# Raw Bass kernel for a four-layer conditioned residual stack: modulated attention, GRU scan and two depthwise causal convolutions, with hand-counted semaphores

A Trainium2 kernel in raw Bass, reviewed for correctness before it was run.

## The reference

~~~python
import numpy as np
import jax
import jax.numpy as jnp
def _softmax(x, axis=-1):
    return jax.nn.softmax(x, axis=axis)
def _gelu(x):
    return jax.nn.gelu(x, approximate=True)
def _silu(x):
    return jax.nn.silu(x)
def _sigmoid(x):
    return jax.nn.sigmoid(x)
def _layernorm(x, axis=-1, eps=1e-05):
    m = jnp.mean(x, axis=axis, keepdims=True)
    v = jnp.var(x, axis=axis, keepdims=True)
    return (x - m) / jnp.sqrt(v + eps)
def _scatter_add(tgt, idx, src, axis=0):
    return tgt.at[idx].add(src)
def _segment_sum(src, seg, n):
    return jax.ops.segment_sum(src, seg, n)
kernel_name = 'mk_cond_resid_d4_seqx_r4_20ee24'
def setup_inputs(seed: int=0):
    np.random.seed(seed)
    _w = jnp.asarray
    def _rec_inputs():
        import jax
        import jax.numpy as jnp
        _rk = jax.random.key(seed)
        x = -0.0003929 + 0.9999 * jax.random.normal(jax.random.fold_in(_rk, 1), (4, 512, 512), jnp.float32)
        _lenS = 512 - jax.random.randint(jax.random.fold_in(_rk, 7), (4,), 0, max(1, 512 // 4) + 1, jnp.int32)
        _lenS2 = 512 - jax.random.randint(jax.random.fold_in(_rk, 8), (4,), 0, max(1, 512 // 4) + 1, jnp.int32)
        cond_2048 = 0.00782532 + 1.00527 * jax.random.normal(jax.random.fold_in(_rk, 11), (4, 512), jnp.float32)
        return (x, cond_2048)
    x, cond_2048 = _rec_inputs()
    def _L0_cond_setup():
        import jax, jax.numpy as jnp
        import numpy as np
        HEADS = 16
        EPS = 1e-06
        def _rms_norm(x, g):
            xf = x.astype(jnp.float32)
            y = xf * jax.lax.rsqrt(jnp.mean(xf * xf, axis=-1, keepdims=True) + EPS)
            return y.astype(x.dtype) * g
        key = jax.random.key(seed)
        ks = jax.random.split(key, 6)
        b, n, dim, emb_dim = (4, 512, 512, 512)
        d_head = dim // HEADS
        return {'x': jax.random.normal(ks[0], (b, n, dim), jnp.float32), 'emb': jax.random.normal(ks[1], (b, 1, emb_dim), jnp.float32), 'W_emb': jax.random.normal(ks[2], (emb_dim, 2 * dim), jnp.float32) * emb_dim ** (-0.5), 'b_emb': jnp.zeros((2 * dim,), jnp.float32), 'g_norm': jnp.ones((dim,), jnp.float32), 'W_qkv': jax.random.normal(ks[3], (dim, 3 * dim), jnp.float32) * dim ** (-0.5), 'g_q': jnp.ones((d_head,), jnp.float32), 'g_k': jnp.ones((d_head,), jnp.float32), 'W_out': jax.random.normal(ks[4], (dim, dim), jnp.float32) * dim ** (-0.5)}
    _L0_cond_all = _L0_cond_setup()
    _L0_cond_in = {k: v for k, v in _L0_cond_all.items() if k in ('W_emb', 'b_emb', 'g_norm', 'W_qkv', 'g_q', 'g_k', 'W_out')}
    del _L0_cond_all
    def _L1_cond_setup():
        import jax, jax.numpy as jnp
        import numpy as np
        B, T, D = (16, 128, 512)
        key = jax.random.key(seed)
        k0, k1, k2, k3 = jax.random.split(key, 4)
        scale = 1.0 / np.sqrt(D)
        return {'initial_state': jax.random.normal(k0, (B, D), jnp.float32), 'inputs': jax.random.normal(k1, (B, T, D), jnp.float32), 'W_ih': jax.random.normal(k2, (D, 3 * D), jnp.float32) * scale, 'W_hh': jax.random.normal(k3, (D, 3 * D), jnp.float32) * scale, 'b_ih': jnp.zeros((3 * D,), jnp.float32), 'b_hh': jnp.zeros((3 * D,), jnp.float32)}
    _L1_cond_all = _L1_cond_setup()
    _L1_cond_in = {k: v for k, v in _L1_cond_all.items() if k in ('W_ih', 'W_hh', 'b_ih', 'b_hh')}
    del _L1_cond_all
    def _L2_cond_setup():
        import jax, jax.numpy as jnp
        import numpy as np
        key = jax.random.key(seed)
        k1, k2 = jax.random.split(key)
        B, T, C, K = (4, 1024, 512, 4)
        x = jax.random.normal(k1, (B, T, C), dtype=jnp.float32)
        w = jax.random.normal(k2, (K, 1, C), dtype=jnp.float32) * 0.1
        return {'x': x, 'w': w}
    _L2_cond_all = _L2_cond_setup()
    _L2_cond_in = {k: v for k, v in _L2_cond_all.items() if k in ()}
    del _L2_cond_all
    def _L3_cond_setup():
        import jax, jax.numpy as jnp
        import numpy as np
        key = jax.random.key(seed)
        k1, k2, k3 = jax.random.split(key, 3)
        B, L, D, K = (4, 1024, 512, 4)
        x = jax.random.normal(k1, (B, L, D), dtype=jnp.float32)
        w = jax.random.normal(k2, (K, 1, D), dtype=jnp.float32) * 0.1
        b = jax.random.normal(k3, (D,), dtype=jnp.float32) * 0.1
        return {'x': x, 'w': w, 'b': b}
    _L3_cond_all = _L3_cond_setup()
    _L3_cond_in = {k: v for k, v in _L3_cond_all.items() if k in ('b',)}
    del _L3_cond_all
    return {'x': x, 'cond_2048': cond_2048, 'L0_cond_W_emb': _L0_cond_in['W_emb'], 'L0_cond_b_emb': _L0_cond_in['b_emb'], 'L0_cond_g_norm': _L0_cond_in['g_norm'], 'L0_cond_W_qkv': _L0_cond_in['W_qkv'], 'L0_cond_g_q': _L0_cond_in['g_q'], 'L0_cond_g_k': _L0_cond_in['g_k'], 'L0_cond_W_out': _L0_cond_in['W_out'], 'L1_cond_W_ih': _L1_cond_in['W_ih'], 'L1_cond_W_hh': _L1_cond_in['W_hh'], 'L1_cond_b_ih': _L1_cond_in['b_ih'], 'L1_cond_b_hh': _L1_cond_in['b_hh'], 'L3_cond_b': _L3_cond_in['b']}
def reference(x, cond_2048, L0_cond_W_emb, L0_cond_b_emb, L0_cond_g_norm, L0_cond_W_qkv, L0_cond_g_q, L0_cond_g_k, L0_cond_W_out, L1_cond_W_ih, L1_cond_W_hh, L1_cond_b_ih, L1_cond_b_hh, L3_cond_b):
    import jax
    import jax.numpy as jnp
    def _L0_cond_ref(x, emb, W_emb, b_emb, g_norm, W_qkv, g_q, g_k, W_out):
        import jax, jax.numpy as jnp
        import numpy as np
        HEADS = 16
        EPS = 1e-06
        def _rms_norm(x, g):
            xf = x.astype(jnp.float32)
            y = xf * jax.lax.rsqrt(jnp.mean(xf * xf, axis=-1, keepdims=True) + EPS)
            return y.astype(x.dtype) * g
        b, n, dim = x.shape
        h = HEADS
        d = dim // h
        scale_shift = emb @ W_emb + b_emb
        scale, shift = jnp.split(scale_shift, 2, axis=-1)
        xn = _rms_norm(x, g_norm) * (1.0 + scale) + shift
        qkv = xn @ W_qkv
        qkv = qkv.reshape(b, n, 3, h, d)
        q, k, v = jnp.moveaxis(qkv, 2, 0)
        q = jnp.swapaxes(q, 1, 2)
        k = jnp.swapaxes(k, 1, 2)
        v = jnp.swapaxes(v, 1, 2)
        q = _rms_norm(q, g_q)
        k = _rms_norm(k, g_k)
        logits = jnp.einsum('bhqd,bhkd->bhqk', q, k) * d ** (-0.5)
        attn = jax.nn.softmax(logits, axis=-1)
        o = jnp.einsum('bhqk,bhkd->bhqd', attn, v)
        o = jnp.swapaxes(o, 1, 2).reshape(b, n, dim)
        return o + o @ W_out
    def _L1_cond_ref(initial_state, inputs, W_ih, W_hh, b_ih, b_hh):
        import jax, jax.numpy as jnp
        import numpy as np
        B, T, D = (16, 128, 512)
        def cell(h, x):
            gi = x @ W_ih + b_ih
            gh = h @ W_hh + b_hh
            i_r, i_z, i_n = jnp.split(gi, 3, axis=-1)
            h_r, h_z, h_n = jnp.split(gh, 3, axis=-1)
            r = jax.nn.sigmoid(i_r + h_r)
            z = jax.nn.sigmoid(i_z + h_z)
            n = jnp.tanh(i_n + r * h_n)
            h_new = (1.0 - z) * n + z * h
            return (h_new, h_new)
        xs = jnp.swapaxes(inputs, 0, 1)
        _, hs = jax.lax.scan(cell, initial_state, xs)
        return jnp.swapaxes(hs, 0, 1)
    def _L2_cond_ref(x, w):
        import jax, jax.numpy as jnp
        import numpy as np
        K = w.shape[0]
        C = x.shape[-1]
        y = jax.lax.conv_general_dilated(x, w, window_strides=(1,), padding=[(K - 1, 0)], dimension_numbers=('NHC', 'HIO', 'NHC'), feature_group_count=C)
        return y
    def _L3_cond_ref(x, w, b):
        import jax, jax.numpy as jnp
        import numpy as np
        K = w.shape[0]
        D = x.shape[-1]
        y = jax.lax.conv_general_dilated(x, w, window_strides=(1,), padding=[(K - 1, 0)], feature_group_count=D, dimension_numbers=('NWC', 'WIO', 'NWC'))
        return y + b
    x = x + _L0_cond_ref(x, cond_2048[:, None, :], L0_cond_W_emb, L0_cond_b_emb, L0_cond_g_norm, L0_cond_W_qkv, L0_cond_g_q, L0_cond_g_k, L0_cond_W_out)
    x = x + _L1_cond_ref(cond_2048, x, L1_cond_W_ih, L1_cond_W_hh, L1_cond_b_ih, L1_cond_b_hh)
    x = x + _L2_cond_ref(x, cond_2048[:, None, :])
    x = x + _L3_cond_ref(x, cond_2048[:, None, :], L3_cond_b)
    return x
_drawn_inputs = setup_inputs
def setup_inputs(seed=0):
    import zlib
    import numpy as np
    out = dict(_drawn_inputs(seed))
    spreads = {'L0_cond_b_emb': (0.0, 0.1),
     'L0_cond_g_norm': (1.0, 0.2),
     'L0_cond_g_q': (1.0, 0.6),
     'L0_cond_g_k': (1.0, 0.6),
     'L1_cond_b_ih': (0.0, 0.329),
     'L1_cond_b_hh': (0.0, 0.53)}
    factors = {'L3_cond_b': 8.0}
    for name, (base, spread) in spreads.items():
        noise = np.random.default_rng([zlib.crc32(name.encode()), seed]).standard_normal(out[name].shape)
        drawn = base * np.exp(spread * noise) if base else spread * noise
        out[name] = jnp.asarray(drawn.astype(out[name].dtype))
    for name, factor in factors.items():
        out[name] = (out[name] * factor).astype(out[name].dtype)
    return out
~~~

## The kernel

A first version; none has passed the check yet.

The kernel keeps the whole activation in SBUF as `seq`, with features split as (g j) over partitions and chunk c, and runs all four layers on it. Attention runs one batch per loop trip through per-engine `Queue` objects that turn named dependencies into semaphore counts. The GRU input projection is precomputed into `gi`. The recurrence then uses 32x32 Vector transposes and two `tensor_tensor_scan` instructions per half, while GpSimd follows two time steps behind with both convolutions. A last block transposes the result back and stores it by DMA.

~~~python
import concourse.bass as bass
from concourse import mybir
from contextlib import ExitStack
F32 = mybir.dt.float32
ALU = mybir.AluOpType
ACT = mybir.ActivationFunctionType
AX = mybir.AxisListType
B, T, D, HEADS = 4, 512, 512, 16
P = 128
C = D // P
NG = 4
DH = D // HEADS
TAPS = B
PAD = TAPS - 1
TP = T + PAD
TB = T // P
NI = C * B
EPS = 1e-6
R_COND, R_GN, R_B3, R_BES, R_BEH, R_BI, R_BH, R_GQ, R_GK = 0, 4, 5, 6, 7, 8, 11, 14, 15
class Queue:
    def __init__(self, sem, unit=1):
        self.sem, self.unit, self.items, self.at = sem, unit, [], {}
    def add(self, name, waits, fn):
        assert name not in self.at, name
        self.items.append((name, waits, fn))
        self.at[name] = len(self.items)
    def run(self, eng, passes, apart=None):
        eng.sem_inc(self.sem, len(self.items) * self.unit)
        with eng.Fori(0, passes) as it:
            passed = {}
            for name, waits, fn in self.items:
                for w in waits:
                    q, other, before = w if len(w) == 3 else (*w, False)
                    n, total = q.at[other], len(q.items)
                    if before:
                        n -= total
                    if passed.get(id(q), -total) >= n:
                        continue
                    passed[id(q)] = n
                    eng.wait_ge(q.sem, (it * total + (total + n)) * q.unit)
                    if apart is not None:
                        eng.sem_inc(apart, 1)
                fn(eng, it).then_inc(self.sem, self.unit)
def regroup(src, dst):
    return (src.rearrange("p (g c j) -> p c g j", g=NG, c=C), dst.rearrange("p (c g j) -> p c g j", g=NG, c=C))
def load_rows(eng, dst, src, sem):
    rows = src.rearrange("(g c j) n -> g j c n", g=NG, c=C)
    for g in range(NG):
        eng.dma_start(dst[32 * g:32 * g + 32], rows[g]).then_inc(sem, 16)
def build(nc, x, cond, W_emb, b_emb, g_norm, W_qkv, g_q, g_k, W_out, W_ih, W_hh, b_ih, b_hh, b3, out):
    with ExitStack() as ctx:
        def sb(name, shape):
            return ctx.enter_context(nc.sbuf_tensor(name, shape, F32))
        def sem(name):
            return ctx.enter_context(nc.semaphore(name))
        bank = [ctx.enter_context(nc.psum_tensor(f"bank{i}", [P, 512], F32)) for i in range(8)]
        whh = sb("whh", [P, C, 3 * D])
        seq = sb("seq", [P, NI, TP])
        ident = sb("ident", [P, P])
        vecT = sb("vecT", [P, C, 32])
        bias_g = sb("bias_g", [P, 3, C])
        tap = sb("tap", [P, TAPS, NI, 2])
        b3x = sb("b3x", [P, NI, 2])
        arena = sb("arena", [P, 48 * T])
        arena2 = sb("arena2", [P, NI * TP])
        gi = arena[:].rearrange("p (t i) -> p t i", i=48)
        seq2 = arena2[:].rearrange("p (i t) -> p i t", i=NI)
        wih = arena2[:, 0:C * 3 * D].rearrange("p (c n) -> p c n", c=C)
        at = [0]
        def take(n):
            at[0] += n
            assert at[0] <= 48 * T
            return arena[:, at[0] - n:at[0]]
        wqkv = take(C * 3 * D).rearrange("p (c n) -> p c n", c=C)
        wout = take(C * D).rearrange("p (c n) -> p c n", c=C)
        x_nat = take(TB * D).rearrange("p (t n) -> p t n", t=TB)
        xp = take(TB * D).rearrange("p (t n) -> p t n", t=TB)
        xnT = take(C * T).rearrange("p (c t) -> p c t", c=C)
        v_nat = take(TB * D).rearrange("p (t n) -> p t n", t=TB)
        oT = take(C * T).rearrange("p (c t) -> p c t", c=C)
        kT = take(2 * T).rearrange("p (a t) -> p a t", a=2)
        qm = take(2 * NG * T).rearrange("p (a g t) -> p a g t", a=2, g=NG)
        qn = take(T)
        sqb = take(T)
        wemb = arena2[:, 0:C * 2 * D].rearrange("p (c n) -> p c n", c=C)
        stage = oT[:, 0, 0:P]
        rnb = sb("rnb", [P, T])
        pT = arena2[:, 0:NG * TB * T].rearrange("p (g b n) -> p g b n", g=NG, b=TB)
        NP = 8
        prob = sb("prob", [P, NP, T])
        small = sb("small", [P, 64])
        mn, sm, ri = small[:, 0:8], small[:, 8:16], small[:, 16:24]
        ssx, lnx, rsx = small[:, 24:28], small[:, 28:32], small[:, 32:36]
        cur = small[:, 36:44].rearrange("p (s c) -> p s c", s=2)
        eps = small[:, 44:45]
        maskn = small[:, 45:49]
        modT = sb("modT", [P, 2, C, B])
        ones = sb("ones", [P, P])
        s_const = sem("s_const")
        s_id = sem("s_id")
        s_wl = sem("s_wl")
        s_vec = sem("s_vec")
        s_emb = sem("s_emb")
        s_mod = sem("s_mod")
        s_modT = sem("s_modT")
        s_wkv = sem("s_wkv")
        s_wout = sem("s_wout")
        n_vec = 4 * 11 + 2 * NG
        with nc.Block() as block:
            @block.sync
            def _(e):
                e.wait_ge(s_const, 1)
                for g in range(NG):
                    cols = slice(128 * g, 128 * g + 128)
                    e.dma_start(stage[32 * g:32 * g + B, :], cond[:, cols]).then_inc(s_vec, 16)
                    rows = [(R_GN, g_norm[cols]), (R_B3, b3[cols]), (R_BES, b_emb[cols]),
                            (R_BEH, b_emb[D + 128 * g:D + 128 * g + 128])]
                    rows += [(R_BI + q, b_ih[q * D + 128 * g:q * D + 128 * g + 128]) for q in range(3)]
                    rows += [(R_BH + q, b_hh[q * D + 128 * g:q * D + 128 * g + 128]) for q in range(3)]
                    for r, v in rows:
                        e.dma_start(stage[32 * g + r:32 * g + r + 1, :],
                                    v.rearrange("(a n) -> a n", a=1)).then_inc(s_vec, 16)
                    for r, v in ((R_GQ, g_q), (R_GK, g_k)):
                        e.dma_start(stage[32 * g + r:32 * g + r + 1, 0:DH],
                                    v.rearrange("(a n) -> a n", a=1)).then_inc(s_vec, 16)
            @block.scalar
            def _(e):
                load_rows(e, wemb, W_emb, s_emb)
                load_rows(e, whh[:], W_qkv, s_wkv)
                load_rows(e, x_nat, W_out, s_wout)
                e.wait_ge(s_wkv, NG * 16)
                for i in range(3 * C):
                    if i % 2 == 0:
                        a, b = regroup(whh[:, i // 3, i % 3 * D:i % 3 * D + D], wqkv[:, i // 3, i % 3 * D:i % 3 * D + D])
                        e.activation(b, a, ACT.Copy)
            @block.gpsimd
            def _(e):
                e.memset(ident[:], 0.0).then_inc(s_id, 1)
                e.wait_ge(s_id, 1)
                e.affine_select(out=ident[:], in_=ident[:], compare_op=ALU.not_equal, fill=1.0, base=0,
                                pattern=[[-1, P]], channel_multiplier=1).then_inc(s_id, 1)
                e.memset(seq[:, :, 0:PAD], 0.0).then_inc(s_id, 1)
            @block.vector
            def _(e):
                e.memset(stage, 0.0).then_inc(s_const, 1)
                e.memset(bank[0][:], 0.0).then_inc(s_const, 1)
                e.memset(ones[:], 0.0).then_inc(s_const, 1)
                e.memset(maskn, 0.0).then_inc(s_const, 1)
                e.memset(eps, EPS).then_inc(s_const, 1)
                e.wait_ge(s_const, 5)
                for g in range(NG):
                    q = slice(32 * g, 32 * g + 32)
                    e.memset(ones[q, q], 1.0).then_inc(s_const, 1)
                    e.memset(maskn[q, g:g + 1], -float(DH) ** -0.5).then_inc(s_const, 1)
                e.wait_ge(s_vec, n_vec * 16 // 1)
                e.transpose(vecT[:], stage.rearrange("p (c i) -> p c i", c=C)).then_inc(s_mod, 1)
                e.wait_ge(s_mod, 1)
                for q in range(2):
                    e.tensor_tensor(bias_g[:, q, :], vecT[:, :, R_BI + q], vecT[:, :, R_BH + q],
                                    ALU.add).then_inc(s_mod, 1)
                e.tensor_copy(bias_g[:, 2, :], vecT[:, :, R_BI + 2]).then_inc(s_mod, 1)
                for h in range(2):
                    for b in range(B):
                        for s in range(2):
                            i = (h * B + b) * 2
                            e.tensor_copy(tap[:, :, i:i + 2, s],
                                          vecT[:, 2 * h:2 * h + 2, 0:TAPS].rearrange("p c k -> p k c"))
                            e.tensor_copy(b3x[:, i:i + 2, s], vecT[:, 2 * h:2 * h + 2, R_B3]).then_inc(s_mod, 1)
                e.wait_ge(s_wkv, NG * 16)
                for i in range(3 * C):
                    if i % 2:
                        a, b = regroup(whh[:, i // 3, i % 3 * D:i % 3 * D + D], wqkv[:, i // 3, i % 3 * D:i % 3 * D + D])
                        e.tensor_copy(b, a)
                e.wait_ge(s_wout, NG * 16)
                for k in range(C):
                    a, b = regroup(x_nat[:, k, :], wout[:, k, :])
                    e.tensor_copy(b, a)
                e.wait_ge(s_modT, 1)
                sT = xp[:, 0, 0:256].rearrange("p (q c i) -> p q c i", q=2, c=C)
                e.transpose(sT, bank[0][:, 0:256].rearrange("p (q c i) -> p q c i", q=2, c=C)).then_inc(s_modT, 1)
                e.wait_ge(s_modT, 2)
                for c in range(C):
                    e.tensor_scalar(modT[:, 0, c, :], sT[:, 0, c, 0:B], vecT[:, c, R_BES:R_BES + 1], 1.0,
                                    ALU.add, ALU.add).then_inc(s_modT, 1)
                    e.tensor_scalar(modT[:, 1, c, :], sT[:, 1, c, 0:B], vecT[:, c, R_BEH:R_BEH + 1], None,
                                    ALU.add).then_inc(s_modT, 1)
                e.wait_ge(s_modT, 2 + 2 * C)
                for c in range(C):
                    e.tensor_scalar(modT[:, 0, c, :], modT[:, 0, c, :], vecT[:, c, R_GN:R_GN + 1], None,
                                    ALU.mult).then_inc(s_modT, 1)
            @block.tensor
            def _(e):
                e.wait_ge(s_emb, NG * 16)
                e.wait_ge(s_const, 2)
                e.wait_ge(s_mod, 1)
                wv = wemb.rearrange("p c (q G n) -> p c q G n", q=2, G=NG)
                for k in range(C):
                    for G in range(NG):
                        last = e.matmul(bank[0][32 * G:32 * G + B, 0:256], vecT[:, k, 0:B], wv[:, k, :, G, :],
                                        start=k == 0, stop=k == C - 1)
                last.then_inc(s_modT, 1)
        qs_, qa, qv, qg, qp = (Queue(sem("l0_load"), 16), Queue(sem("l0_act")), Queue(sem("l0_dve")),
                               Queue(sem("l0_pool")), Queue(sem("l0_pe")))
        xv = x.rearrange("b (t p) n -> b p t n", p=P)
        qs_.add("x", [(qa, "xp3", True)],
                lambda e, b: e.dma_start(x_nat, xv[bass.ds(b, 1)].rearrange("a p t n -> p (a t) n")))
        def halves(view, b):
            return view
        seq5 = seq[:].rearrange("p (h b c) t -> p h b c t", h=2, b=B)
        def seq_at(c, b):
            return seq5[:, c // 2, bass.ds(b, 1), c % 2, PAD:TP]
        for t in range(TB):
            qa.add(f"sq{t}", [(qs_, "x"), (qp, "ks3", True)] + [(qa, f"sq{t - 1}")] * (t > 0),
                   lambda e, b, t=t: e.activation(sqb, x_nat[:, t, :], ACT.Square, accum_out=ssx[:, t:t + 1]))
        def group(e, t):
            a, b = regroup(x_nat[:, t, :], xp[:, t, :])
            return e.activation(b, a, ACT.Copy)
        for t in range(TB):
            qa.add(f"xp{t}", [(qg, "o23", True)], lambda e, b, t=t: group(e, t))
        qa.add("lnx", [(qa, "sq3")], lambda e, b: e.activation(lnx, ssx, ACT.Ln, bias=eps, scale=1.0 / D))
        qa.add("rsx", [(qa, "lnx")], lambda e, b: e.activation(rsx, lnx, ACT.Exp, scale=-0.5))
        qv.add("cur", [], lambda e, b: e.tensor_copy(cur, modT[:].rearrange("p s c b -> p (s c) b")[:, :, bass.ds(b, 1)]
                                                    .rearrange("p (s c) b -> p s (c b)", s=2)))
        for t in range(TB):
            qv.add(f"xn{t}", [(qa, "rsx"), (qp, "tx3")],
                   lambda e, b, t=t: e.tensor_scalar(xp[:, t, :], xp[:, t, :], rsx[:, t:t + 1], None, ALU.mult))
        def transposes(e, dst, src, c):
            for t in range(TB):
                last = e.transpose(dst[:, 128 * t:128 * t + 128],
                                   src[:, t, 128 * c:128 * c + 128], ident[:])
            return last
        for c in range(C):
            qp.add(f"tx{c}", [(qa, "xp3"), (qv, "o13", True)],
                   lambda e, b, c=c: transposes(e, bank[c], xp, c))
            qa.add(f"xr{c}", [(qp, f"tx{c}")],
                   lambda e, b, c=c: e.activation(seq_at(c, b), bank[c][:].rearrange("p (a t) -> p a t", a=1), ACT.Copy))
        for c in range(C):
            qp.add(f"tn{c}", [(qv, "xn3")], lambda e, b, c=c: transposes(e, bank[4 + c], xp, c))
            qv.add(f"xt{c}", [(qp, f"tn{c}"), (qp, "k3", True), (qv, "cur")],
                   lambda e, b, c=c: e.tensor_scalar(xnT[:, c, :], bank[4 + c][:], cur[:, 0, c:c + 1],
                                                     cur[:, 1, c:c + 1], ALU.mult, ALU.add))
        def vproj(e, b, t):
            for k in range(C):
                last = e.matmul(bank[t][:], xnT[:, k, 128 * t:128 * t + 128], wqkv[:, k, 2 * D:3 * D],
                                start=k == 0, stop=k == C - 1)
            return last
        for t in range(TB):
            qp.add(f"v{t}", [(qv, "xt3"), (qa, f"xr{t}")], lambda e, b, t=t: vproj(e, b, t))
            qa.add(f"ve{t}", [(qp, f"v{t}"), (qp, "pv3", True)],
                   lambda e, b, t=t: e.activation(v_nat[:, t, :], bank[t][:], ACT.Copy))
        QK, SS, OB = 5, 6, 7
        wq = wqkv.rearrange("p k (s c n) -> p k s c n", s=3, c=C)
        def proj(e, b, s, c):
            for k in range(C):
                last = e.matmul(bank[QK][:], wq[:, k, s, c], xnT[:, k, :], start=k == 0, stop=k == C - 1)
            return last
        def norm_start(s, c):
            n = "qk"[s]
            prior = (qv, "xt3") if (s, c) == (0, 0) else (qv, f"qn{c}" if s else f"kn{c - 1}")
            qp.add(f"{n}{c}", [prior, (qv, "xt3")], lambda e, b: proj(e, b, s, c))
            qa.add(f"{n}2{c}", [(qp, f"{n}{c}"), (qp, f"{'q' if s else 'k'}s{c if s else c - 1}")
                                if (s, c) != (0, 0) else (qa, "sq3")],
                   lambda e, b: e.activation(sqb, bank[QK][:], ACT.Square))
        def norm_end(s, c):
            n = "qk"[s]
            qp.add(f"{n}s{c}", [(qa, f"{n}2{c}"), (qv, "xt3")],
                   lambda e, b: e.matmul(bank[SS][:], ones[:], sqb, start=True, stop=True))
            qa.add(f"{n}l{c}", [(qp, f"{n}s{c}"), (qv, f"qn{c}") if s else
                                ((qv, f"kn{c - 1}") if c else (qv, "kn3", True))],
                   lambda e, b: e.activation(rnb[:], bank[SS][:], ACT.Ln, bias=eps, scale=1.0 / DH))
            qa.add(f"{n}r{c}", [(qa, f"{n}l{c}")],
                   lambda e, b: e.activation(rnb[:], rnb[:], ACT.Exp, scale=-0.5))
            if s == 0:
                qv.add(f"qn{c}", [(qa, f"qr{c}"), (qg, f"qm{c - 1}3") if c else (qg, "qm33", True)],
                       lambda e, b: e.scalar_tensor_tensor(qn, bank[QK][:], vecT[:, 0, R_GQ:R_GQ + 1], rnb[:],
                                                           ALU.mult, ALU.mult))
                for g in range(NG):
                    free = (qp, f"S{16 * (c - 2) + 15}") if c >= 2 else (qp, f"S{16 * (c + 2) + 15}", True)
                    qg.add(f"qm{c}{g}", [(qv, f"qn{c}"), free],
                           lambda e, b, g=g: e.tensor_scalar(qm[:, c % 2, g, :], qn, maskn[:, g:g + 1], 1.0,
                                                             ALU.mult, ALU.mult))
            else:
                free = (qp, f"S{16 * (c - 2) + 15}") if c >= 2 else (qp, f"S{16 * (c + 2) + 15}", True)
                qv.add(f"kn{c}", [(qa, f"kr{c}"), free],
                       lambda e, b: e.scalar_tensor_tensor(kT[:, c % 2, :], bank[QK][:], vecT[:, 0, R_GK:R_GK + 1],
                                                           rnb[:], ALU.mult, ALU.mult))
        NS = 3
        LAG = 3
        def products(m):
            c, g, t = m // 16, m // 4 % 4, m % 4
            if m == 0:
                free = (qa, "ve2")
            elif m < NS:
                free = (qa, "ve2")
            else:
                free = (qa, f"e{m - NS}")
            qp.add(f"S{m}", [(qg, f"qm{c}3"), (qv, f"kn{c}"), free],
                   lambda e, b: e.matmul(bank[m % NS][:], qm[:, c % 2, g, 128 * t:128 * t + 128], kT[:, c % 2, :],
                                         start=True, stop=True))
            r = slice(m % NP, m % NP + 1)
            qv.add(f"mn{m}", [(qp, f"S{m}"), (qa, f"e{m - NP}") if m >= NP else (qa, f"e{64 + m - NP}", True)],
                   lambda e, b: e.tensor_reduce(mn[:, r], bank[m % NS][:], AX.X, ALU.min))
            qa.add(f"e{m}", [(qv, f"mn{m}"), (qp, f"T{m - NP}") if m >= NP else (qp, f"T{64 + m - NP}", True),
                             (qv, f"ri{m - NP}") if m >= NP else (qv, f"ri{64 + m - NP}", True)],
                   lambda e, b: e.activation(prob[:, m % NP, :], bank[m % NS][:], ACT.Exp, bias=mn[:, r], scale=-1.0,
                                             accum_out=sm[:, r]))
            qv.add(f"ri{m}", [(qa, f"e{m}"), (qg, f"n{m - NP}") if m >= NP else (qg, f"n{64 + m - NP}", True)],
                   lambda e, b: e.reciprocal(ri[:, r], sm[:, r]))
            qg.add(f"n{m}", [(qv, f"ri{m}")],
                   lambda e, b: e.tensor_scalar(prob[:, m % NP, :], prob[:, m % NP, :], ri[:, r], 1.0,
                                                ALU.mult, ALU.mult))
        def turn(m):
            c, g, t = m // 16, m // 4 % 4, m % 4
            dst = bank[3 + m % 2]
            def tr(e, b):
                for k in range(TB):
                    last = e.transpose(dst[:, 128 * k:128 * k + 128], prob[:, m % NP, 128 * k:128 * k + 128], ident[:])
                return last
            qe = (qa, qv)[m % 2]
            prior = (qe, f"p{m - 2}") if m >= 2 else ((qa, "ve3") if m == 0 else (qv, "xt3"))
            qp.add(f"T{m}", [(qg, f"n{m}"), prior], tr)
            free = (qp, f"pv{c - 1}") if c else (qp, "pv3", True)
            if m % 2 == 0:
                qa.add(f"p{m}", [(qp, f"T{m}"), free], lambda e, b: e.activation(pT[:, g, t, :], dst[:], ACT.Copy))
            else:
                qv.add(f"p{m}", [(qp, f"T{m}"), free], lambda e, b: e.tensor_copy(pT[:, g, t, :], dst[:]))
        def values(c):
            def pv(e, b):
                for k in range(TB):
                    for g in range(NG):
                        last = e.matmul(bank[OB][32 * g:32 * g + DH, :],
                                        v_nat[:, k, 128 * c + 32 * g:128 * c + 32 * g + DH],
                                        pT[:, g, :, 128 * k:128 * k + 128], start=k == 0, stop=k == TB - 1)
                return last
            qp.add(f"pv{c}", [(qa, f"p{16 * c + 14}"), (qv, f"p{16 * c + 15}"), (qa, f"ve3"),
                              (qa, f"oe{c - 1}") if c else (qv, "xt3")], pv)
            qa.add(f"oe{c}", [(qp, f"pv{c}"), (qv, "o13", True)],
                   lambda e, b: e.activation(oT[:, c, :], bank[OB][:], ACT.Copy))
        norm_start(0, 0)
        norm_end(0, 0)
        norm_start(1, 0)
        norm_end(1, 0)
        for m in range(64 + LAG + 1):
            if m < 64:
                products(m)
                if m // 16 < 3:
                    c1 = m // 16 + 1
                    {1: lambda: norm_start(0, c1), 4: lambda: norm_end(0, c1),
                     7: lambda: norm_start(1, c1), 10: lambda: norm_end(1, c1)}.get(m % 16, lambda: None)()
            if m >= 19 and m % 16 == LAG:
                values(m // 16 - 1)
            if LAG <= m < 64 + LAG:
                turn(m - LAG)
        wo = wout.rearrange("p k (c n) -> p k c n", c=C)
        OBANK = [5, 6, 0, 1]
        def oproj(e, b, c):
            for k in range(C):
                last = e.matmul(bank[OBANK[c]][:], wo[:, k, c], oT[:, k, :], start=k == 0, stop=k == C - 1)
            return last
        for c in range(C):
            qp.add(f"op{c}", [(qa, "oe3"), (qa, "e63"), (qv, "kn3")], lambda e, b, c=c: oproj(e, b, c))
            tmp = xp[:, c, :]
            qv.add(f"o1{c}", [(qp, f"op{c}"), (qg, f"o2{c}", True)],
                   lambda e, b, c=c, tmp=tmp: e.tensor_tensor(tmp, bank[OBANK[c]][:], oT[:, c, :], ALU.add))
            qg.add(f"o2{c}", [(qv, f"o1{c}"), (qa, f"xr{c}")],
                   lambda e, b, c=c, tmp=tmp: e.tensor_tensor(seq_at(c, b), seq_at(c, b),
                                                              tmp.rearrange("p (a t) -> p a t", a=1), ALU.add))
        s_wih = sem("s_wih")
        s_whh = sem("s_whh")
        s_reg = sem("s_reg")
        s_apart = sem("s_apart")
        with nc.Block() as block:
            @block.sync
            def _(e):
                load_rows(e, whh[:], W_hh, s_whh)
                qs_.run(e, B)
                e.wait_ge(qp.sem, B * len(qp.items) + qp.at["k3"])
                load_rows(e, wqkv, W_ih, s_wih)
                e.wait_ge(s_whh, NG * 16)
                e.wait_ge(s_wih, NG * 16)
            @block.scalar
            def _(e):
                qa.run(e, B)
            @block.vector
            def _(e):
                qv.run(e, B)
            @block.gpsimd
            def _(e):
                qg.run(e, B, apart=s_apart)
            @block.tensor
            def _(e):
                qp.run(e, B)
        ga, gv, gp = Queue(sem("gi_act")), Queue(sem("gi_dve")), Queue(sem("gi_pe"))
        wi = wih.rearrange("p k (q c n) -> p k q c n", q=3, c=C)
        gi6 = arena[:].rearrange("p (t q h b c) -> p t q h b c", q=3, h=2, b=B, c=2)
        for i in range(3 * C):
            q, c = i // C, i % C
            def prod(e, b, i=i, q=q, c=c):
                for k in range(C):
                    last = e.matmul(bank[i % 6][:], wi[:, k, q, c], seq_at(k, b), start=k == 0, stop=k == C - 1)
                return last
            qe = (ga, gv)[i % 2]
            gp.add(f"g{i}", [(qe, f"g{i - 6}") if i >= 6 else (qe, f"g{i + 6}", True)], prod)
            dst = gi6[:, :, q, c // 2, :, c % 2]
            if i % 2 == 0:
                ga.add(f"g{i}", [(gp, f"g{i}")], lambda e, b, i=i, q=q, c=c, dst=dst: e.activation(
                    dst[:, :, bass.ds(b, 1)], bank[i % 6][:].rearrange("p (t a) -> p t a", a=1), ACT.Identity,
                    bias=bias_g[:, q, c:c + 1]))
            else:
                gv.add(f"g{i}", [(gp, f"g{i}")], lambda e, b, i=i, q=q, c=c, dst=dst: e.tensor_scalar(
                    dst[:, :, bass.ds(b, 1)], bank[i % 6][:].rearrange("p (t a) -> p t a", a=1),
                    bias_g[:, q, c:c + 1], None, ALU.add))
        with nc.Block() as block:
            def regroup_ih(e, first, copy):
                for i in range(first, 3 * C, 2):
                    a, b = regroup(wqkv[:, i // 3, i % 3 * D:i % 3 * D + D], wih[:, i // 3, i % 3 * D:i % 3 * D + D])
                    copy(b, a).then_inc(s_reg, 1)
                e.wait_ge(s_reg, 3 * C)
            @block.tensor
            def _(e):
                e.wait_ge(s_reg, 3 * C)
                gp.run(e, B)
            @block.scalar
            def _(e):
                regroup_ih(e, 0, lambda b, a: e.activation(b, a, ACT.Copy))
                ga.run(e, B)
            @block.vector
            def _(e):
                regroup_ih(e, 1, lambda b, a: e.tensor_copy(b, a))
                gv.run(e, B)
        used = [0]
        prob_flat = prob[:].rearrange("p a t -> p (a t)")
        def tile(shape):
            n = 1
            for d in shape[1:]:
                n *= d
            used[0] += n
            assert used[0] <= NP * T
            v = prob_flat[:, used[0] - n:used[0]]
            return v if len(shape) == 2 else v.rearrange("p (a b) -> p a b", a=shape[1])
        hb = tile([P, 2, 4 * NI])
        tr_rz = tile([P, 2, P])
        s_rz_ = tile([P, 2 * NI])
        gin = tile([P, 2, 2 * NI])
        r_d0 = tile([P, 2 * NI])
        n_d1 = tile([P, 2, P])
        scA = tile([P, 2 * NI])
        m_d0 = tile([P, 4 * NI])
        z_d1 = tile([P, 4 * NI])
        brow = tile([P, NG, P])
        row0 = tile([P, B])
        prd = tile([P, 2, TAPS * NI * 2])
        st = {n: sem(n) for n in ("s_clear", "s_brow", "s_h", "s_rz", "s_n", "s_tr", "s_sum", "s_sig", "s_pre", "s_gi",
                                  "s_tanh", "s_hold", "s_x3", "s_pool")}
        RZ, BN = 0, ((1, 2), (3, 4))
        def every(ap, n):
            return ap.rearrange("p (i s) -> p i s", s=n)
        N_CLEAR = 14
        with nc.Block() as block:
            @block.sync
            def _(e):
                e.wait_ge(st["s_clear"], 1)
                e.dma_start(brow[0:1], b_hh[2 * D:3 * D].rearrange("(a g n) -> a g n", a=1, g=NG)).then_inc(st["s_brow"], 16)
                e.wait_ge(st["s_brow"], 16)
            @block.vector
            def _(e):
                c = st["s_clear"]
                e.memset(brow[:], 0.0).then_inc(c, 1)
                for v in (row0[:], r_d0[:], m_d0[:], n_d1[:], bank[RZ][:], bank[1][:], bank[2][:], bank[3][:],
                          bank[4][:], seq2[:, :, 0:PAD]):
                    e.memset(v, 0.0).then_inc(c, 1)
                e.memset(z_d1[:], -1.0).then_inc(c, 1)
                e.wait_ge(c, 12)
                e.memset(row0[0:1, :], 1.0).then_inc(c, 1)
                e.memset(every(z_d1[:], 4)[:, :, 0], 0.0).then_inc(c, 1)
                e.wait_ge(c, N_CLEAR)
                with e.Fori(0, T // 2) as it:
                    for u in range(2):
                        t = it * 2 + u
                        t1, h1, h2 = e.snap(t + 1), e.snap(2 * t + 1), e.snap(2 * t + 2)
                        t4 = [e.snap(4 * t + i) for i in (1, 2, 3, 4)]
                        h4 = e.snap(2 * t + 4)
                        now = e.snap(t + PAD)
                        def turn_rz(q):
                            e.transpose(tr_rz[:, q, :].rearrange("p (h i c) -> p h c i", c=2, h=2),
                                        bank[RZ][:, P * q:P * q + P].rearrange("p (h c i) -> p h c i", h=2, c=2)
                                        ).then_inc(st["s_tr"], 1)
                        def add_gi(q):
                            s = slice(NI * q, NI * q + NI)
                            e.tensor_tensor(s_rz_[:, s].rearrange("p (h i) -> p h i", h=2),
                                            tr_rz[:, q, :].rearrange("p (h i) -> p h i", h=2)[:, :, 0:8],
                                            gin[:, u, s].rearrange("p (h i) -> p h i", h=2),
                                            ALU.add).then_inc(st["s_sum"], 1)
                        def turn_n(h):
                            e.wait_ge(st["s_n"], (h1, h2)[h])
                            e.transpose(n_d1[:, h, :].rearrange("p (i c s) -> p c i s", c=2, s=2)[:, :, :, 0],
                                        bank[BN[h][u]][:, 0:64].rearrange("p (c i) -> p c i", c=2)
                                        ).then_inc(st["s_tr"], 1)
                        def scan_a(h):
                            s = slice(NI * h, NI * h + NI)
                            e.tensor_tensor_scan(scA[:, s], r_d0[:, s], n_d1[:, h, 0:NI], 0.0, ALU.mult, ALU.add
                                                 ).then_inc(st["s_pre"], 1)
                        def scan_b(h):
                            e.wait_ge(st["s_tanh"], (h1, h2)[h])
                            s = slice(2 * NI * h, 2 * NI * h + 2 * NI)
                            e.tensor_tensor_scan(hb[:, 1 - u, s], m_d0[:, s], z_d1[:, s], 0.0, ALU.subtract, ALU.mult
                                                 ).then_inc(st["s_h"], 1)
                        e.wait_ge(st["s_gi"], t1)
                        e.wait_ge(st["s_rz"], t1)
                        turn_rz(0)
                        e.wait_ge(st["s_tr"], t4[0])
                        add_gi(0)
                        turn_rz(1)
                        turn_n(0)
                        e.wait_ge(st["s_tr"], t4[1])
                        add_gi(1)
                        e.wait_ge(st["s_tr"], t4[2])
                        e.wait_ge(st["s_sig"], h1)
                        scan_a(0)
                        scan_b(0)
                        turn_n(1)
                        e.wait_ge(st["s_tr"], t4[3])
                        scan_a(1)
                        scan_b(1)
                        e.wait_ge(st["s_h"], h4)
                        e.tensor_tensor(seq[:, :, bass.ds(now, 1)], seq[:, :, bass.ds(now, 1)],
                                        every(hb[:, 1 - u, :], 4)[:, :, 3:4], ALU.add).then_inc(st["s_x3"], 1)
            @block.scalar
            def _(e):
                e.wait_ge(st["s_clear"], N_CLEAR)
                e.preload_act_table_set("sigmoid_and_others")
                n_in = n_d1[:, :, 0:NI].rearrange("p h (i s) -> p h i s", s=2)[:, :, :, 1]
                def bring(t, u):
                    e.activation(gin[:, u:u + 1, :], gi[:, bass.ds(t, 1), 0:2 * NI], ACT.Copy)
                    e.activation(n_in, gi[:, bass.ds(t, 1), 2 * NI:3 * NI].rearrange("p a (h i) -> p (a h) i", h=2),
                                 ACT.Copy).then_inc(st["s_gi"], 1)
                for h in range(2):
                    src = vecT[:, 2 * h:2 * h + 2, 0:B].rearrange("p c b -> p b c")
                    s = slice(2 * NI * h, 2 * NI * h + 2 * NI)
                    e.activation(hb[:, 0, s].rearrange("p (b c s) -> p b c s", b=B, c=2)[:, :, :, 3], src, ACT.Copy)
                    e.activation(m_d0[:, s].rearrange("p (b c s) -> p b c s", b=B, c=2)[:, :, :, 2], src,
                                 ACT.Copy).then_inc(st["s_h"], 1)
                with e.Fori(0, T // 2) as it:
                    for u in range(2):
                        t = it * 2 + u
                        h1, h2, h4 = e.snap(2 * t + 1), e.snap(2 * t + 2), e.snap(2 * t + 4)
                        bring(e.snap(t), u)
                        e.wait_ge(st["s_sum"], h1)
                        e.activation(every(r_d0[:], 2)[:, :, 1], s_rz_[:, 0:NI], ACT.Sigmoid).then_inc(st["s_sig"], 1)
                        e.wait_ge(st["s_sum"], h2)
                        e.activation(every(z_d1[:], 4)[:, :, 2], s_rz_[:, NI:2 * NI], ACT.Sigmoid).then_inc(st["s_sig"], 1)
                        for h in range(2):
                            e.wait_ge(st["s_pre"], (h1, h2)[h])
                            pre = every(scA[:, NI * h:NI * h + NI], 2)[:, :, 1:2]
                            dst = m_d0[:, 2 * NI * h:2 * NI * h + 2 * NI].rearrange("p (i a s) -> p i a s", a=2, s=2)
                            e.activation(dst[:, :, :, 1], pre.broadcast_to([P, 8, 2]), ACT.Tanh, scale=-1.0
                                         ).then_inc(st["s_tanh"], 1)
                        e.wait_ge(st["s_h"], h4)
                        e.activation(every(m_d0[:], 4)[:, :, 2], every(hb[:, 1 - u, :], 4)[:, :, 3], ACT.Copy)
            @block.tensor
            def _(e):
                e.wait_ge(st["s_clear"], N_CLEAR)
                e.wait_ge(st["s_brow"], 16)
                def bias(u):
                    for h in range(2):
                        for G in range(NG):
                            e.matmul(bank[BN[h][u]][32 * G:32 * G + B, 0:64], row0[:], brow[:, G, 64 * h:64 * h + 64],
                                     start=True, stop=False)
                bias(0)
                wv = whh[:].rearrange("p c (q G n) -> p c q G n", q=3, G=NG)
                with e.Fori(0, T // 2) as it:
                    for u in range(2):
                        t = it * 2 + u
                        h1, h2 = e.snap(2 * t + 1), e.snap(2 * t + 2)
                        hv = hb[:, u, :].rearrange("p (h b c s) -> p h b c s", h=2, c=2, s=4)
                        for k in range(C):
                            if k % 2 == 0:
                                e.wait_ge(st["s_h"], (h1, h2)[k // 2])
                            for G in range(NG):
                                last = e.matmul(bank[RZ][32 * G:32 * G + B, 0:2 * P], hv[:, k // 2, :, k % 2, 3],
                                                wv[:, k, 0:2, G, :], start=k == 0, stop=k == C - 1)
                        last.then_inc(st["s_rz"], 1)
                        for h in range(2):
                            for k in range(C):
                                for G in range(NG):
                                    last = e.matmul(bank[BN[h][u]][32 * G:32 * G + B, 0:64],
                                                    hv[:, k // 2, :, k % 2, 3],
                                                    wv[:, k, 2, G, 64 * h:64 * h + 64], start=False, stop=k == C - 1)
                            last.then_inc(st["s_n"], 1)
                        bias(1 - u)
            @block.gpsimd
            def _(e):
                e.wait_ge(st["s_clear"], N_CLEAR)
                s = st["s_pool"]
                def wait(sem_, n):
                    e.wait_ge(sem_, n)
                    e.sem_inc(s_apart, 1)
                with e.Fori(0, T // 2) as it:
                    t = e.snap(it * 2)
                    t3 = e.snap(it * 2 + PAD)
                    wait(st["s_x3"], it * 2 + 2)
                    def conv(src, n):
                        for k in range(TAPS):
                            w = 2 * NI
                            last = e.tensor_tensor(prd[:, 0, w * k:w * k + w].rearrange("p (i s) -> p i s", s=2),
                                                   tap[:, k], src[:, :, bass.ds(t + k, 2)], ALU.mult)
                        last.then_inc(s, 1)
                        wait(s, it * 9 + n)
                        e.tensor_tensor(prd[:, 1, 0:64], prd[:, 0, 0:64], prd[:, 0, 64:128], ALU.add).then_inc(s, 1)
                        wait(s, it * 9 + n + 1)
                        e.tensor_tensor(prd[:, 1, 64:96], prd[:, 1, 0:32], prd[:, 1, 32:64], ALU.add).then_inc(s, 1)
                        wait(s, it * 9 + n + 2)
                    part = prd[:, 1, 64:96].rearrange("p (i s) -> p i s", s=2)
                    conv(seq, 1)
                    e.tensor_tensor(seq2[:, :, bass.ds(t3, 2)], seq[:, :, bass.ds(t3, 2)], part, ALU.add).then_inc(s, 1)
                    wait(s, it * 9 + 4)
                    conv(seq2, 5)
                    e.tensor_tensor(prd[:, 1, 96:128].rearrange("p (i s) -> p i s", s=2), part, b3x[:], ALU.add).then_inc(s, 1)
                    wait(s, it * 9 + 8)
                    e.tensor_tensor(seq[:, :, bass.ds(t, 2)], seq2[:, :, bass.ds(t3, 2)],
                                    prd[:, 1, 96:128].rearrange("p (i s) -> p i s", s=2), ALU.add).then_inc(s, 1)
                    wait(s, it * 9 + 9)
        stg = arena[:, 0:C * T].rearrange("p (c t) -> p c t", c=C)
        nat = arena[:, C * T:C * T + TB * D].rearrange("p (t n) -> p t n", t=TB)
        fv, fa, fp, fs = Queue(sem("out_dve")), Queue(sem("out_act")), Queue(sem("out_pe")), Queue(sem("out_dma"), 16)
        ov = out.rearrange("b (t p) n -> b p t n", p=P)
        for h in range(2):
            fv.add(f"c{h}", [(fp, "t3", True)], lambda e, b, h=h: e.tensor_copy(
                stg[:, 2 * h:2 * h + 2, :].rearrange("p (a c) t -> p a c t", a=1), seq5[:, h, bass.ds(b, 1), :, 0:T]))
        OUTB = (2, 4, 5, 6)
        for t in range(TB):
            def tr(e, b, t=t):
                for c in range(C):
                    last = e.transpose(bank[OUTB[t]][:].rearrange("p (g c j) -> p g c j", g=NG, c=C)[:, :, c, :],
                                       stg[:, c, 128 * t:128 * t + 128], ident[:])
                return last
            fp.add(f"t{t}", [(fv, "c1"), (fa, f"o{t}", True)], tr)
            fa.add(f"o{t}", [(fp, f"t{t}"), (fs, f"s{t}", True)],
                   lambda e, b, t=t: e.activation(nat[:, t, :], bank[OUTB[t]][:], ACT.Copy))
            fs.add(f"s{t}", [(fa, f"o{t}")], lambda e, b, t=t: e.dma_start(
                ov[bass.ds(b, 1), :, t, :].rearrange("a p n -> p (a n)"), nat[:, t, :]))
        with nc.Block() as block:
            @block.vector
            def _(e):
                fv.run(e, B)
            @block.tensor
            def _(e):
                fp.run(e, B)
            @block.scalar
            def _(e):
                fa.run(e, B)
            @block.sync
            def _(e):
                fs.run(e, B)
                e.wait_ge(fs.sem, (B + 1) * TB * 16)
_INS = ['x', 'cond_2048', 'L0_cond_W_emb', 'L0_cond_b_emb', 'L0_cond_g_norm', 'L0_cond_W_qkv', 'L0_cond_g_q',
        'L0_cond_g_k', 'L0_cond_W_out', 'L1_cond_W_ih', 'L1_cond_W_hh', 'L1_cond_b_ih', 'L1_cond_b_hh', 'L3_cond_b']
def kernel(**inputs):
    import numpy as np
    import concourse.bacc as bacc
    from concourse.bass_utils import run_bass_kernel_spmd
    nc = bacc.Bacc("TRN2", target_bir_lowering=False, num_devices=1)
    arrays, args = {}, []
    for name in _INS:
        a = np.ascontiguousarray(inputs[name])
        arrays[f"in_{name}"] = a
        args.append(nc.dram_tensor(f"in_{name}", a.shape, mybir.dt.from_np(a.dtype), kind="ExternalInput").ap())
    args.append(nc.dram_tensor("out_0", (B, T, D), F32, kind="ExternalOutput").ap())
    build(nc, *args)
    r = run_bass_kernel_spmd(nc, [arrays], core_ids=[0])
    return r.results[0]["out_0"]
~~~

## The check

The check is the build for the chip, then a run in the instruction-level simulator with its race detector on. The run must end, and the outputs must be finite and agree with the reference within bounds. The ways it can end:

A. it passes
B. a data race: two accesses to the same memory (SBUF, PSUM or DRAM) that nothing orders, a PSUM bank conflict among them
C. a semaphore race: a wait that different increments can meet, or an increment or clear that is not ordered with a wait and can change what the wait sees
D. deadlock or hang: instructions wait on each other for ever, whether the build finds the cycle, the simulator stops, or the run times out
E. NaN or inf turns up in an output or on the way
F. wrong values: finite, but they differ from the reference by more than the check allows
G. a read of memory that was never written or still holds another tile's data, or an access out of bounds
H. the build refuses the kernel: no space, an operand or instruction that the hardware rules do not allow, or a check of the builder such as low-precision accumulation
I. the chip stops the program with an error

## The review, before the run

**Setup block.** `n_vec` is 4·11+8 = 52, and each of the four groups issues 1+4+6+2 = 13 DMAs, so the wait matches. `stage`, `bank[0]` and `ones` are cleared before use, in order, through `s_const`. `s_emb`, `s_wkv` and `s_wout` are each waited on only at their full total. The `s_modT` counts 1, 2 and 10 match.

**Space.** The arena slices sum to exactly 48·512 = 24576. The SBUF total is about 209.8 kB against about 208 KiB. It fits, narrowly.

**Queue arithmetic.** The initial `sem_inc` of `total` satisfies the previous-pass waits of trip 0. Later thresholds are `it*total + total + n`. For compute engines all increments on a queue's semaphore come from one in-order engine, so each threshold has one meaning.

**Attention banks.**
- Banks 0–2 (`S{m}`) wait on `e{m-3}`, which itself follows `mn{m-3}`.
- Banks 3 and 4 (`T{m}`) wait on `p{m-2}`.
- Bank 5 is released by `qn`/`kn`, bank 6 through the ACT count of `q2`/`k2`, and bank 7 by `oe{c-1}`.
- `op` waits on `oe3`, `e63` and `kn3`, and the next trip's `tx` waits on `o13`.

**Attention buffers.** The `prob`, `sm`, `ri`, `mn`, `kT`, `qm`, `pT`, `xp` and `sqb` reuses all carry a wait. In program order no engine waits on something queued behind it: `pv0` follows `T15`, and `qn1` follows `qr1`. The sign trick is right: S is negated, `mn` is minus the largest logit, and `scale=-1.0` restores it.

**GRU.**
- Per step, `s_tr` rises by 4 and `s_sum`, `s_sig`, `s_n`, `s_pre` and `s_tanh` by 2. `s_h` starts at 2 from ACT, so `h4 = 2t+4` is correct.
- `bias(1 - u)` runs after `s_h >= 2t+2`, so the earlier `turn_n` reads of those banks are done.
- The scan gives n, z(h−n), then n+z(h−n), provided the scan computes data0 minus state.
- Unused PSUM partitions are zeroed before the transposes read them. The dangling bias groups sit in banks 1 and 3, which `OUTB` avoids.

**Convolutions.** There are nine `s_pool` increments per trip, waited on at 1 to 9. GpSimd reads `seq` columns up to 2it+4 while Vector is at 2it+5 or later. Results go to columns 2it and 2it+1, which later trips no longer read.

**Output block, least trust.** `fs` puts four stores per trip on one semaphore, 16 each: `fs.add(f"s{t}", [(fa, f"o{t}")], ...)`. ACT reuses each quarter of `nat` behind a partial count: `fa.add(f"o{t}", [(fp, f"t{t}"), (fs, f"s{t}", True)], ...)`.

In trip 1, `o0` waits for (4+1)·16 = 80. The semaphore starts at 64, and `s0` to `s3` of trip 0 may all be in flight, since `s1` waits only on `o1` and never on `s0`. Any one of the four, or a mix of their engine-wise increments, can bring it to 80. Nothing then proves that `s0` has finished reading `nat[:, 0, :]`. `o1` at 96 and `o2` at 112 have the same problem; only `o3` at 128 covers all four stores.

The Trainium skill's DMA page says completion is not FIFO per issuing engine and asks for one semaphore per in-flight slot. Every other DMA semaphore here is waited on at a full total or has one transfer outstanding. This one relies on queue order that no line provides. If the detector treats one SP queue as FIFO, the kernel probably passes; otherwise it reports this wait, or the `nat` overwrite itself.

**Smaller doubts.** Size-1 merges such as `"a p n -> p (a n)"`, strided Vector transpose outputs and positional argument orders rest on the builder.

A 0.32, B 0.12, C 0.40, D 0.03, E 0.01, F 0.04, G 0.02, H 0.05, I 0.01

Forecast: C

## The result

The version failed with a semaphore race.

~~~text
SemaphoreRace: Activation (I-4176) waits for semaphore $138 out_dma >= 80, which can be met by SP (I-4223) (incremented it to 80) and also by SP (I-4247) (incremented it to 128): on hardware the wait may pass after either.
~~~

## The repair

A later version passed the same check. Against the failing version:

~~~diff
--- before.py
+++ after.py
@@ -18,29 +18,35 @@
 EPS = 1e-6
 R_COND, R_GN, R_B3, R_BES, R_BEH, R_BI, R_BH, R_GQ, R_GK = 0, 4, 5, 6, 7, 8, 11, 14, 15
 class Queue:
-    def __init__(self, sem, unit=1):
-        self.sem, self.unit, self.items, self.at = sem, unit, [], {}
+    def __init__(self, sem):
+        self.sem, self.items, self.at = sem, [], {}
     def add(self, name, waits, fn):
         assert name not in self.at, name
         self.items.append((name, waits, fn))
         self.at[name] = len(self.items)
     def run(self, eng, passes, apart=None):
-        eng.sem_inc(self.sem, len(self.items) * self.unit)
+        dma = isinstance(self.sem, list)
+        for sem in self.sem if dma else [self.sem]:
+            eng.sem_inc(sem, 16 if dma else len(self.items))
         with eng.Fori(0, passes) as it:
             passed = {}
-            for name, waits, fn in self.items:
+            for i, (name, waits, fn) in enumerate(self.items):
                 for w in waits:
                     q, other, before = w if len(w) == 3 else (*w, False)
                     n, total = q.at[other], len(q.items)
-                    if before:
-                        n -= total
-                    if passed.get(id(q), -total) >= n:
-                        continue
-                    passed[id(q)] = n
-                    eng.wait_ge(q.sem, (it * total + (total + n)) * q.unit)
+                    if isinstance(q.sem, list):
+                        sem, value = q.sem[n - 1], (it + (1 if before else 2)) * 16
+                    else:
+                        if before:
+                            n -= total
+                        if passed.get(id(q), -total) >= n:
+                            continue
+                        passed[id(q)] = n
+                        sem, value = q.sem, it * total + (total + n)
+                    eng.wait_ge(sem, value)
                     if apart is not None:
                         eng.sem_inc(apart, 1)
-                fn(eng, it).then_inc(self.sem, self.unit)
+                fn(eng, it).then_inc(self.sem[i] if dma else self.sem, 16 if dma else 1)
 def regroup(src, dst):
     return (src.rearrange("p (g c j) -> p c g j", g=NG, c=C), dst.rearrange("p (c g j) -> p c g j", g=NG, c=C))
 def load_rows(eng, dst, src, sem):
@@ -199,7 +205,7 @@
                         last = e.matmul(bank[0][32 * G:32 * G + B, 0:256], vecT[:, k, 0:B], wv[:, k, :, G, :],
                                         start=k == 0, stop=k == C - 1)
                 last.then_inc(s_modT, 1)
-        qs_, qa, qv, qg, qp = (Queue(sem("l0_load"), 16), Queue(sem("l0_act")), Queue(sem("l0_dve")),
+        qs_, qa, qv, qg, qp = (Queue([sem("l0_load")]), Queue(sem("l0_act")), Queue(sem("l0_dve")),
                                Queue(sem("l0_pool")), Queue(sem("l0_pe")))
         xv = x.rearrange("b (t p) n -> b p t n", p=P)
         qs_.add("x", [(qa, "xp3", True)],
@@ -622,7 +628,7 @@
                     wait(s, it * 9 + 9)
         stg = arena[:, 0:C * T].rearrange("p (c t) -> p c t", c=C)
         nat = arena[:, C * T:C * T + TB * D].rearrange("p (t n) -> p t n", t=TB)
-        fv, fa, fp, fs = Queue(sem("out_dve")), Queue(sem("out_act")), Queue(sem("out_pe")), Queue(sem("out_dma"), 16)
+        fv, fa, fp, fs = Queue(sem("out_dve")), Queue(sem("out_act")), Queue(sem("out_pe")), Queue([sem(f"out_dma{t}") for t in range(TB)])
         ov = out.rearrange("b (t p) n -> b p t n", p=P)
         for h in range(2):
             fv.add(f"c{h}", [(fp, "t3", True)], lambda e, b, h=h: e.tensor_copy(
@@ -652,7 +658,8 @@
             @block.sync
             def _(e):
                 fs.run(e, B)
-                e.wait_ge(fs.sem, (B + 1) * TB * 16)
+                for s in fs.sem:
+                    e.wait_ge(s, (B + 1) * 16)
 _INS = ['x', 'cond_2048', 'L0_cond_W_emb', 'L0_cond_b_emb', 'L0_cond_g_norm', 'L0_cond_W_qkv', 'L0_cond_g_q',
         'L0_cond_g_k', 'L0_cond_W_out', 'L1_cond_W_ih', 'L1_cond_W_hh', 'L1_cond_b_ih', 'L1_cond_b_hh', 'L3_cond_b']
 def kernel(**inputs):
~~~

## Which parts matter

Each of these was run through the same check:

- only the part of the repair at lines 28 to 31 (from `eng.sem_inc(self.sem, len(self.items) * self.unit)`) of the failing version: deadlocked ("DeadlockException: Deadlock detected! / simulate(): machine quiescent with 5 timeline(s) still parked — deadlock: /   core 0 I-1841: parked on SemWait { wait: SyncWait { sync_type: semaphore, id: 111, ant_name: Some("l0_dve"), wait_mode: sem_ge_reg, wait_value: None, wait_reg: Some("Pool_tmp_1838") }, receive_overhead_ns: 8 }")
- the repair without its part at lines 21 to 22 (from `def __init__(self, sem, unit=1):`) of the failing version: passed the check

## Why

The fault is in the output block, in how `fs` counts its stores. Four items, `s0` to `s3`, share one semaphore: `Queue(sem("out_dma"), 16)`. Each item waits only for its own copy, as in `fs.add(f"s{t}", [(fa, f"o{t}")], ...)`, so no store waits for another to finish. ACT nevertheless tries to pick out single stores from the shared count, through `(fs, f"s{t}", True)` on `o{t}`.

The numbers come from `eng.wait_ge(q.sem, (it * total + (total + n)) * q.unit)`. The queue first adds 4·16 = 64. For `s0` with `before` set, n = 1 − 4 = −3. In trip 0 the wait is (0 + 4 − 3)·16 = 16, already met. In trip 1 it is (4 + 4 − 3)·16 = 80, and no other wait of ACT on `out_dma` has that value.

The wait at 80 is meant to say that `s0` of trip 0 has landed. All four stores of trip 0 can be in flight by then, and together they raise the count from 64 to 128. Any one of them, or a mix of their engine-wise increments, can take it to 80.

This is what the message says: `out_dma >= 80` can be met by the increment to 80 and also by the one to 128. By value these are the first and fourth increments of trip 0. If a store other than `s0` meets the wait, ACT may write `nat[:, 0, :]` while `s0` still reads it. The waits at 96 and 112 have the same weakness. Even 128 is not proof here: `s0` of trip 1 can be issued once `o0` of trip 1 has run, and its increment can stand in for a store of trip 0.

The cure is one semaphore per queue item:

- `Queue([sem(f"out_dma{t}") for t in range(TB)])`;
- the increment on `self.sem[i]`;
- the wait `q.sem[n - 1], (it + (1 if before else 2)) * 16`.

In trip 1, `o0` now waits for `out_dma0` ≥ 32, which is 16 from the start plus 16 from `s0` of trip 0. The next increment of that semaphore is `s0` of trip 1, which SP issues only after `o0` of trip 1. One increment can meet each wait, so the ordering is real and the check is not merely silenced. The final waits at (B + 1)·16 = 80 follow from the list.

The load queue `qs_` was not at fault. It has one item, and (it·1 + 1 + 1)·16 equals the new (it + 2)·16. It becomes a list so that it fits the new rule.

The `__init__` hunk is tidying: the repair without it passed, because `unit` is then left unused at its default.

The hunk at lines 28 to 31 does not work alone. No queue is a list yet, so `l0_load` starts at 1 where it used to start at 16, while the old wait still multiplies by 16. ACT's first item, `sq0`, waits for 32, and the load brings the count only to 1 + 16 = 17.

Behind `sq0` in ACT's order stand `xp3` and `rsx`. SP in trip 1 and PE at `tx0` wait for `xp3`, and Vector at `xn0` waits for `rsx`. Pool's first item `qm00` waits for `qn0`, which stands behind `xn0` in Vector's order. That agrees with the printed line of Pool parked on `l0_dve` and with five parked timelines. The other four places are worked out from the code.

No run isolates a minimal set of hunks. A smaller change would be to make every `o{t}` wait on `(fs, "s3", True)`, which is the full 128 in trip 1, asked before any store of trip 1 is issued (not run). It would lose overlap between stores and copies. The runs also do not show whether any `nat` slice was in fact overwritten early.

## On a chip

It could do harm on a chip: the Trainium skill's DMA page says completion is not FIFO per issuing engine and that increments from several DMAs in flight can fill one another's count on a shared semaphore. ACT could then overwrite a slice of `nat` that a store is still reading, and output rows would carry the next batch's data. No run on a chip is shown, and ACT's copy in trip 1 also waits for fresh copies and transposes, so how often it would strike is unknown.

## The review in hindsight

The review forecast C and named this wait. The deciding step was computing trip 1's threshold, "`o0` waits for (4+1)·16 = 80. The semaphore starts at 64", and then asking which increments could supply the missing 16. It saw that "`s1` waits only on `o1` and never on `s0`", so all four stores can be in flight. The tool message gives the same 80 and the same upper value, 128. The review's remark that `o3` at 128 covers all four stores leaves out the stores of trip 1, which can add to the count by then.

It also separated this queue from the other DMA semaphores by asking of each whether the wait is at a full total or only one transfer is outstanding. The repair agrees: the single-item load queue keeps the same thresholds.

Its remaining hedge, "If the detector treats one SP queue as FIFO, the kernel probably passes", carried 0.32 for a pass. The DMA page it had just cited already denied that order for the chip. On this wait, what stayed open was the checker's own model.

## What to carry to other kernels

When one semaphore counts several DMAs that can be in flight together, only a wait for the total of every DMA that can have been issued by then without a wait for the earlier ones says which transfers have landed; a smaller threshold can be met by any of them. Work out the threshold for the second loop trip and list every increment that can be outstanding then. Give each slot in flight its own semaphore, as the skill's DMA page asks. When a counter scheme changes, change the starting value, the increment and the wait together: one of these changed alone deadlocked here.
